# A change to a kernel

A Trainium2 kernel in raw Bass. Each change is traced through the code before it is run; then its result is given, and at the end why.

## The inputs

From the reference program:

~~~python
kernel_name = 'mk_seq_postln_d2_jaxref_r8_5e0c7b'
~~~

The reference program's inputs, by name, type and shape:

~~~text
L0_attn_x: float32 [4, 512, 256]
L0_attn_q_kernel: float32 [256, 256]
L0_attn_k_kernel: float32 [256, 64]
L0_attn_v_kernel: float32 [256, 64]
L0_attn_out_kernel: float32 [256, 256]
L0_ffn_w_gating: float32 [2, 256, 1024]
L0_ffn_w_linear: float32 [1024, 256]
L1_attn_Wq: float32 [256, 1024]
L1_attn_Wk: float32 [256, 1024]
L1_attn_Wv: float32 [256, 2048]
L1_attn_Wg: float32 [256, 2048]
L1_attn_Ws: float32 [256, 1024]
L1_attn_Wo: float32 [2048, 256]
L1_attn_g_norm_weight: float32 [128]
L1_ffn_SU_ug: float32 [256]
L1_ffn_SU_dp: float32 [1024]
L1_ffn_Wscale_ug: float32 [2048]
L1_ffn_Wscale_dp: float32 [256]
L1_ffn_W_up: float32 [1024, 256]
L1_ffn_W_gate: float32 [1024, 256]
L1_ffn_W_down: float32 [256, 1024]
~~~

## The kernel

This version passes the check below. Parts that the changes do not touch are left out, as marked.

~~~python
import numpy as np
import concourse.bass as bass
from concourse import mybir
from contextlib import ExitStack
BATCH, T, C = 4, 512, 256
TOK = 128
NCH = T // TOK
KT = C // 128
HEADS, KV, HD = 16, 4, 16
QK = C + KV * HD
QKV = C + 2 * KV * HD
FF = 1024
FT = FF // 128
H1, DK, DV = 16, 64, 128
PAIRS = H1 // 2
QKS, VG = 3 * 128, 4 * 128
LN_EPS, RMS_EPS, GNORM_EPS = 1e-5, 1e-6, 1e-5
CLAMP = 32.0
def build_program(nc, a, out, stop=4):
    f32, f16, bf16, f8 = mybir.dt.float32, mybir.dt.float16, mybir.dt.bfloat16, mybir.dt.float8e4
    i32, u16 = mybir.dt.int32, mybir.dt.uint16
    MAGIC = 1.5 * 2.0 ** 20
    ALU, ACT, AX = mybir.AluOpType, mybir.ActivationFunctionType, mybir.AxisListType
    ctx = ExitStack()
    with ctx:
        def sb(name, shape, dt=f32):
            return ctx.enter_context(nc.sbuf_tensor(name + "_sb", shape, dt))
        def sem(name):
            return ctx.enter_context(nc.semaphore(name))
        x = sb("x", [128, BATCH, NCH, C])
        ident = sb("ident", [128, 128])
        ident16 = sb("ident16", [128, 128], f16)
        identb = sb("identb", [128, 128], bf16)
        mask = sb("mask", [128, 128])
        half = sb("half", [128, 8])
        had = sb("had", [128, 2, 128])
        w_out1 = sb("w_out1", [128, H1, C])
        gnorm = sb("gnorm", [128, 1])
        xs = sb("xs", [128, NCH, C])
        res = sb("res", [128, NCH, C])
        bn = sb("bn", [128, NCH, 6])
        moments = sb("moments", [128, NCH, 2])
        ln_var = sb("ln_var", [128, NCH])
        ln_rstd = sb("ln_rstd", [128, NCH])
        A_WORDS, B_WORDS = 16384, 25700
        region_a = sb("region_a", [128, A_WORDS])
        region_b = sb("region_b", [128, B_WORDS])
        at = [0]
        def view(words, pattern=None, **kw):
            v = region_b[:, at[0]:at[0] + words]
            at[0] += words
            assert at[0] <= B_WORDS
            return v.rearrange(pattern, **kw) if pattern else v
        q4t = region_a[:, 0:8192].bitcast(f16).rearrange("p (b h t) -> p b h t", b=BATCH, h=8)
        kzt = region_a[:, 8192:16384].bitcast(f16).rearrange("p (b k z t) -> p b k z t", b=BATCH, k=KV, z=2)
        enc_all = view(BATCH * KV * NCH * 64, "p (u c n) -> p u c n", u=BATCH * KV, c=NCH)
# ... lines 57 to 70 left out
        v_now = view(NCH * 32, "p (c d) -> p c d", c=NCH)
# ... lines 72 to 77 left out
        at[0] = prep_at
        probs = view(4 * 2 * T, "p (s z t) -> p s z t", s=4, z=2)
        enc_sb = view(T)
        rden = view(16)
        w_magic = view(2048)
        at[0] = phase2_at
        enc_now = view(NCH * C, "p (c n) -> p c n", c=NCH)
        enc_t = view(KT * T, "p (k t) -> p k t", k=KT)
        x_e4 = view(NCH * C // 4).bitcast(f8)
        x_b16 = view(NCH * C // 2).bitcast(bf16).rearrange("p (c n) -> p c n", c=NCH)
        xt_b16 = view(KT * T // 2).bitcast(bf16).rearrange("p (k t) -> p k t", k=KT)
        gelu_g = view(T).bitcast(bf16).rearrange("p (s t) -> p s t", s=2)
        hid = view(FT * T // 2).bitcast(bf16)
        hid_magic = view(T).bitcast(bf16)
        hid_sum = view(2 * T)
        hid_r = view(FT * T // 2).bitcast(bf16)
        w_all = region_a[:, 0:KT * PAIRS * (QKS + VG)].rearrange("p (k a n) -> p k a n", k=KT, a=PAIRS)
# ... lines 95 to 99 left out
        w_now = view(KT * QKS, "p (k n) -> p k n", k=KT)
# ... lines 101 to 136 left out
        ps = ctx.enter_context(nc.psum_tensor("ps", [128, 8, 512], f32))
        names = """consts_loaded w0_loaded ident_cast
            xt0_loaded qkv_done ssq_done var_done rstd_done v_copied qn_done ropeparts_done rope_done
            hi_done lo_done q4t_placed kz_placed q4t_copied kzt_copied pads_done kz_zeroed
            v_staged scores_done exp_done probs_free enc_copied enc_turned rden_done enc_done
            ff0_loaded w_magic_ready w_sum_ready w_raw_used enc_staged enc0_turned enc0_t_ready out0_done
            res_ready bn_ready moments_ready ln_var_ready ln_rstd_ready ln_ready
            x_e4_ready x_b16_ready xb_turned xt_b16_ready gate0_done up0_done gelu_ready hid_ready
            exp2_ready magic_ready hid_sum_ready hid_r_ready down0_done
            w1_loaded gnorm_folded xs_staged x_turned xt_ready w_staged
            q_done k_done s_done vg_done q_ready k_ready s_clipped e_ready vg_read gate_ready
            a_done a_masked k_turned e_turned ktok_ready etok_ready csum_ready cinv_ready
            dv_done dk_done statek_ready statev_ready ok_done okn_ready ok_turned top_ready shifted_ready
            pv_ready total_ready pv_turned pc_ready b_done b_masked o_done ssq1_ready total2_ready var1_ready
            gain_ready og_ready og_turned ot_ready wo_done
            w2_loaded wu_done wu_scaled wd_done wd_stage x4_staged x4_turned xt4_ready gate1_done up1_done silu_ready
            hid1_ready down1_done out_stored""".split()
        S = {n: sem(n) for n in names}
        (consts_loaded, w0_loaded, ident_cast, xt0_loaded, qkv_done, ssq_done, var_done, rstd_done, v_copied,
         qn_done, ropeparts_done, rope_done, hi_done, lo_done, q4t_placed, kz_placed, q4t_copied, kzt_copied,
         pads_done, kz_zeroed, v_staged, scores_done, exp_done, probs_free, enc_copied, enc_turned, rden_done,
         enc_done, ff0_loaded, w_magic_ready, w_sum_ready, w_raw_used, enc_staged, enc0_turned, enc0_t_ready,
         out0_done, res_ready, bn_ready, moments_ready, ln_var_ready, ln_rstd_ready, ln_ready, x_e4_ready,
         x_b16_ready, xb_turned, xt_b16_ready, gate0_done, up0_done, gelu_ready, hid_ready, exp2_ready,
         magic_ready, hid_sum_ready, hid_r_ready, down0_done, w1_loaded, gnorm_folded, xs_staged, x_turned,
         xt_ready, w_staged, q_done, k_done, s_done, vg_done, q_ready, k_ready, s_clipped, e_ready, vg_read,
         gate_ready, a_done, a_masked, k_turned, e_turned, ktok_ready, etok_ready, csum_ready, cinv_ready,
         dv_done, dk_done, statek_ready, statev_ready, ok_done, okn_ready, ok_turned, top_ready,
         shifted_ready, pv_ready, total_ready, pv_turned, pc_ready, b_done, b_masked, o_done, ssq1_ready,
         total2_ready, var1_ready, gain_ready, og_ready, og_turned, ot_ready, wo_done, w2_loaded, wu_done,
         wu_scaled, wd_done, wd_stage, x4_staged, x4_turned, xt4_ready, gate1_done, up1_done, silu_ready,
         hid1_ready, down1_done, out_stored) = [S[n] for n in names]
        UNITS = BATCH * KV
        PAIRSTEPS = 2 * NCH
        def ln_power(pool, n):
            pool.wait_ge(ln_var_ready, n + 1)
            nc.gpsimd.tensor_tensor(ln_rstd[:, :], ln_var[:, :], half[:, 0:NCH], ALU.pow).then_inc(ln_rstd_ready, 1)
        def layer_norm(dve, n, dst):
            dve.wait_ge(res_ready, n + 1)
            for c in range(NCH):
                last = nc.vector.bn_stats(bn[:, c, :], res[:, c, :])
            last.then_inc(bn_ready, 1)
            dve.wait_ge(bn_ready, n + 1)
            for c in range(NCH):
                last = nc.vector.bn_aggr(moments[:, c, :], bn[:, c, :])
            last.then_inc(moments_ready, 1)
            dve.wait_ge(moments_ready, n + 1)
            nc.vector.tensor_scalar(ln_var[:, :].unsqueeze(2), moments[:, :, 1:2], LN_EPS, None, ALU.add).then_inc(ln_var_ready, 1)
            dve.wait_ge(ln_rstd_ready, n + 1)
            for c in range(NCH):
                last = nc.vector.tensor_scalar(dst[:, c, :], res[:, c, :], moments[:, c, 0:1], ln_rstd[:, c:c + 1],
                                               ALU.subtract, ALU.mult)
            last.then_inc(ln_ready, 1)
        block = ctx.enter_context(nc.Block())
        @block.sync
        def _(sp):
            for dst, src in ((w_qkv, a["w_qkv"]), (ident[:, :], a["ident"]),
                             (cos_t, a["cos"]), (sin_t, a["sin"])):
                sp.dma_start(dst, src).then_inc(w0_loaded, 16)
            with sp.Fori(0, BATCH) as b:
                sp.wait_ge(qkv_done, b * NCH)
                sp.dma_start(xt0, a["x_t"][b]).then_inc(xt0_loaded, 16)
            for dst, src in ((x[:, :, :, :], a["x"]), (mask[:, :], a["mask"]),
                             (w_out0, a["w_out0"]), (had[:, :, :], a["had"])):
                sp.dma_start(dst, src).then_inc(consts_loaded, 16)
            for n in range(3):
                if n:
                    sp.wait_ge(w_raw_used, n)
                sp.dma_start(w_raw, a["w_ff0"][n]).then_inc(ff0_loaded, 16)
            sp.wait_ge(enc_done, UNITS)
            for k in range(KT):
                sp.dma_start(w_all[:, k], a["w_all"][:, k]).then_inc(w1_loaded, 16)
            sp.dma_start(w_out1[:, :, :], a["w_out1"]).then_inc(w1_loaded, 16)
            sp.dma_start(gnorm[:, :], a["gnorm"]).then_inc(w1_loaded, 16)
            if stop == 3:
                sp.wait_ge(ln_ready, 3 * BATCH)
                sp.dma_start(out, x[:, :, :, :]).then_inc(out_stored, 16)
                sp.wait_ge(out_stored, 16)
            sp.wait_ge(wo_done, BATCH)
            for dst, src in ((wu_raw, a["w_ug"]), (wd_raw, a["w_down"]), (su_ug, a["su_ug"]), (su_dp, a["su_dp"]),
                             (ws_ug, a["ws_ug"]), (ws_dp, a["ws_dp"])):
                sp.dma_start(dst, src).then_inc(w2_loaded, 16)
            with sp.Fori(0, BATCH) as b:
                sp.wait_ge(ln_ready, 3 * BATCH + b + 1)
                sp.dma_start(out[:, bass.ds(b, 1)], x[:, bass.ds(b, 1)]).then_inc(out_stored, 16)
            sp.wait_ge(out_stored, 16 * BATCH)
            if stop == 2:
                sp.wait_ge(ln_ready, 2 * BATCH)
                sp.dma_start(out, x[:, :, :, :]).then_inc(out_stored, 16)
                sp.wait_ge(out_stored, 16)
        @block.gpsimd
        def _(pool):
            nc.gpsimd.memset(half[:, :], -0.5)
            nc.gpsimd.memset(v_all[:, :, :, :, 16:17], 1.0)
            nc.gpsimd.memset(v_all[:, :, :, :, 17:32], 0.0)
            nc.gpsimd.memset(kz, 0.0).then_inc(pads_done, 1)
            pool.wait_ge(pads_done, 1)
            nc.gpsimd.memset(v_now, 0.0).then_inc(probs_free, 2)
            pool.wait_ge(probs_free, 2)
            with pool.Fori(0, BATCH) as b:
                pool.wait_ge(var_done, b + 1)
                nc.gpsimd.tensor_tensor(rstd0, var0, half[:, :].rearrange("p (k c) -> p k c", k=2),
                                        ALU.pow).then_inc(rstd_done, 1)
            v_flat = v_all.rearrange("p b k c d -> p (b k) c d")
            with pool.Fori(0, UNITS) as u:
                pool.wait_ge(v_copied, BATCH)
                pool.wait_ge(probs_free, u * NCH + 2)
                nc.gpsimd.tensor_scalar(v_now, v_flat[:, bass.ds(u, 1)].rearrange("p a c d -> p (a c) d"), 1.0, None, ALU.mult).then_inc(v_staged, 1)
            pool.wait_ge(enc_done, UNITS)
            with pool.Fori(0, BATCH) as b:
                pool.wait_ge(enc0_turned, b)
                nc.gpsimd.tensor_scalar(enc_now.rearrange("p c (k n) -> p c k n", k=KV),
                                        enc_all[:, bass.ds(b * KV, KV)].rearrange("p k c n -> p c k n"),
                                        1.0, None, ALU.mult).then_inc(enc_staged, 1)
                for n in range(2):
                    ln_power(pool, b * 2 + n)
            pool.wait_ge(w1_loaded, 4 * 16)
            nc.gpsimd.tensor_scalar(w_out1[:, :, :], w_out1[:, :, :], gnorm[:, :], 0.5, ALU.mult,
                                    ALU.mult).then_inc(gnorm_folded, 1)
            pool.wait_ge(ln_ready, 2 * BATCH)
            nc.gpsimd.memset(qz[0], 0.0)
            nc.gpsimd.memset(qz[1], 0.0)
            nc.gpsimd.memset(pcz, 0.0).then_inc(pads_done, 1)
            with pool.Fori(0, BATCH) as b:
                pool.wait_ge(x_turned, b)
                nc.gpsimd.tensor_scalar(xs[:, :, :], x[:, bass.ds(b, 1)].rearrange("p a c n -> p (a c) n"), 1.0, None,
                                        ALU.mult).then_inc(xs_staged, 1)
                def stage_weights(it, p):
                    pool.wait_ge(s_done, it)
                    nc.gpsimd.tensor_scalar(w_now, w_all[:, :, bass.ds(p, 1), 0:QKS].rearrange("p k a n -> p k (a n)"),
                                            1.0, None, ALU.mult).then_inc(w_staged, 1)
                def gain_power(it):
                    pool.wait_ge(var1_ready, it + 1)
                    nc.gpsimd.tensor_tensor(gain, var1, half[:, :], ALU.pow).then_inc(gain_ready, 1)
                stage_weights(b * PAIRS, 0)
                with pool.Fori(0, PAIRS - 1) as p:
                    stage_weights(b * PAIRS + p + 1, p + 1)
                    gain_power(b * PAIRS + p)
                gain_power(b * PAIRS + (PAIRS - 1))
                ln_power(pool, 2 * BATCH + b)
            with pool.Fori(0, BATCH) as b:
                pool.wait_ge(down1_done, b)
                pool.wait_ge(res_ready, 3 * BATCH + b)
                pool.wait_ge(ln_ready, 3 * BATCH)
                nc.gpsimd.tensor_scalar(xs[:, :, :], x[:, bass.ds(b, 1)].rearrange("p a c n -> p (a c) n"), 1.0, None,
                                        ALU.mult).then_inc(x4_staged, 1)
                ln_power(pool, 3 * BATCH + b)
        @block.scalar
        def _(act):
            act.wait_ge(pads_done, 1)
            with act.Fori(0, BATCH) as b:
                for c in range(NCH):
# ... lines 289 to 316 left out
            with act.Fori(0, BATCH) as b:
                act.wait_ge(enc0_turned, b + 1)
                nc.scalar.copy(enc_t, ps[:, 0:2, :]).then_inc(enc0_t_ready, 1)
                act.wait_ge(xb_turned, b + 1)
                nc.scalar.copy(xt_b16.rearrange("p k t -> p (k t)"), ps[:, 0, :].bitcast(bf16)).then_inc(xt_b16_ready, 1)
                for m in range(FT):
                    act.wait_ge(gate0_done, b * FT + (m + 1))
                    act.wait_ge(hid_ready, b * FT + max(m - 1, 0))
                    nc.scalar.activation(gelu_g[:, m % 2], ps[:, 4 + 2 * (m % 2), :],
                                         ACT.Gelu_apprx_tanh).then_inc(gelu_ready, 1)
            act.wait_ge(pads_done, 2)
            def act_project(it, j):
                for step in act_project_steps(it, j):
                    step()
            def act_project_steps(it, j):
                def queries():
                    act.wait_ge(q_done, it + 1)
                    nc.scalar.activation(qz[j][0:64, 0, :], ps[0:64, 0, :], ACT.Copy, scale=DK ** -0.5)
                    nc.scalar.activation(qz[j][64:128, 1, :], ps[64:128, 0, :], ACT.Copy,
                                         scale=DK ** -0.5).then_inc(q_ready, 1)
                def gates():
                    act.wait_ge(s_clipped, it + 1)
                    nc.scalar.activation(et[j], clipped, ACT.Exp).then_inc(e_ready, 1)
                def values(c):
                    def f():
                        act.wait_ge(vg_done, it * NCH + (c + 1))
                        act.wait_ge(gate_ready, it * NCH + max(c - 1, 0))
                        nc.scalar.copy(v1[j][:, c, :], ps[:, (c + 1) % 2, 0:256])
                        nc.scalar.activation(tanh_g[:, c % 2], ps[:, (c + 1) % 2, 256:512], ACT.Tanh,
                                             scale=0.5).then_inc(vg_read, 1)
                    return f
# ... lines 348 to 387 left out
        def _(dve):
# ... lines 389 to 396 left out
            with dve.Fori(0, BATCH) as b:
# ... lines 398 to 417 left out
                dve.wait_ge(ropeparts_done, b + 1)
                nc.vector.tensor_tensor(rope_a, rope_a, rope_b, ALU.add).then_inc(rope_done, 1)
                dve.wait_ge(hi_done, b + 1)
                qv = rope_a[:, :, 0:C].rearrange("p c (h d) -> p c h d", d=HD)
# ... lines 422 to 431 left out
            for n, dst in enumerate((w_ff0[:, 0, :], w_ff0[:, 1, :], w_lin0.rearrange("p k n -> p (k n)"))):
# ... lines 433 to 435 left out
                nc.vector.tensor_scalar(w_magic.bitcast(i32), w_raw.bitcast(i32), 0x7F800000, None,
                                        ALU.bitwise_and).then_inc(w_magic_ready, 1)
                dve.wait_ge(w_magic_ready, 2 * n + 1)
                nc.vector.tensor_scalar(w_magic, w_magic, 2.0 ** -6, MAGIC, ALU.max, ALU.mult).then_inc(w_magic_ready, 1)
                dve.wait_ge(w_magic_ready, 2 * n + 2)
                nc.vector.tensor_tensor(w_sum, w_raw, w_magic, ALU.add).then_inc(w_sum_ready, 1)
                dve.wait_ge(w_sum_ready, n + 1)
                nc.vector.tensor_tensor(dst, w_sum, w_magic, ALU.subtract).then_inc(w_raw_used, 1)
            with dve.Fori(0, UNITS) as u:
                dve.wait_ge(probs_free, u * NCH + (NCH + 2))
# ... lines 446 to 451 left out
                nc.vector.tensor_tensor(enc_all[:, bass.ds(u, 1)].rearrange("p a c (g d) -> p (a c g) d", g=4),
                                        turned[:, :, :, 0:16].rearrange("p c g d -> p (c g) d"),
                                        rden.unsqueeze(2).to_broadcast([128, 16, 16]), ALU.mult).then_inc(enc_done, 1)
            dve.wait_ge(consts_loaded, 4 * 16)
            with dve.Fori(0, BATCH) as b:
                dve.wait_ge(out0_done, b + 1)
                dve.wait_ge(ln_ready, 2 * b)
                nc.vector.tensor_tensor(res[:, :, :], x[:, bass.ds(b, 1)].rearrange("p a c n -> p (a c) n"),
                                        ps[:, 2:4, :].rearrange("p s (c n) -> p (s c) n", c=2), ALU.add).then_inc(res_ready, 1)
                layer_norm(dve, 2 * b, xs)
                dve.wait_ge(ln_ready, 2 * b + 1)
                xs_flat = xs[:, :, :].rearrange("p c n -> p (c n)")
                nc.vector.tensor_copy(x_e4, xs_flat, saturate=False).then_inc(x_e4_ready, 1)
                dve.wait_ge(x_e4_ready, b + 1)
                nc.vector.tensor_copy(x_b16.rearrange("p c n -> p (c n)"), x_e4).then_inc(x_b16_ready, 1)
                for m in range(FT):
                    dve.wait_ge(gelu_ready, b * FT + (m + 1))
                    dve.wait_ge(up0_done, b * FT + (m + 1))
                    nc.vector.tensor_tensor(hid[:, m * T:(m + 1) * T], gelu_g[:, m % 2], ps[:, 5 + 2 * (m % 2), :],
                                            ALU.mult).then_inc(hid_ready, 1)
                    if m % 2:
                        w, n = slice((m - 1) * T, (m + 1) * T), b * (FT // 2) + m // 2
                        dve.wait_ge(hid_ready, b * FT + (m + 1))
                        nc.vector.tensor_scalar(hid_magic.bitcast(u16), hid[:, w].bitcast(u16), 0x7F80, None,
                                                ALU.bitwise_and).then_inc(exp2_ready, 1)
                        dve.wait_ge(exp2_ready, n + 1)
                        nc.vector.tensor_scalar(hid_magic, hid_magic, 2.0 ** -6, MAGIC, ALU.max,
                                                ALU.mult).then_inc(magic_ready, 1)
                        dve.wait_ge(magic_ready, n + 1)
                        nc.vector.tensor_tensor(hid_sum, hid[:, w], hid_magic, ALU.add).then_inc(hid_sum_ready, 1)
                        dve.wait_ge(hid_sum_ready, n + 1)
                        nc.vector.tensor_tensor(hid_r[:, w], hid_sum, hid_magic, ALU.subtract).then_inc(hid_r_ready, 1)
                dve.wait_ge(down0_done, b + 1)
                dve.wait_ge(ln_ready, 2 * b + 1)
                nc.vector.tensor_tensor(res[:, :, :], xs[:, :, :], ps[:, 2:4, :].rearrange("p s (c n) -> p (s c) n", c=2),
                                        ALU.add).then_inc(res_ready, 1)
                layer_norm(dve, 2 * b + 1, x[:, bass.ds(b, 1)].rearrange("p a c n -> p (a c) n"))
            dve.wait_ge(pads_done, 2)
            def dve_project_steps(it, j):
                def keys():
                    dve.wait_ge(k_done, it + 1)
                    nc.vector.tensor_copy(kt_[j], ps[:, 1, :]).then_inc(k_ready, 1)
                def clip():
                    dve.wait_ge(s_done, it + 1)
                    dve.wait_ge(e_ready, it)
                    nc.vector.tensor_scalar(clipped, ps[:, 0, :], CLAMP, -CLAMP, ALU.min, ALU.max).then_inc(s_clipped, 1)
                def gate(c):
                    def f():
                        dve.wait_ge(vg_read, it * NCH + (c + 1))
                        nc.vector.scalar_tensor_tensor(gs[j][:, c, :], tanh_g[:, c % 2], 1.0, ps[:, (c + 1) % 2, 256:512],
                                                       ALU.add, ALU.mult).then_inc(gate_ready, 1)
                    return f
                return [keys, clip] + [gate(c) for c in range(NCH)]
            mask_all = mask[:, :].unsqueeze(1).to_broadcast([128, 2 * NCH, TOK])
            def dve_pair(it, j, nxt):
                dve.wait_ge(a_done, it + 1)
                nc.vector.tensor_tensor(am.rearrange("p c h t -> p (c h) t"),
                                        ps[:, 2:4, :].rearrange("p s (a t) -> p (s a) t", t=TOK), mask_all,
                                        ALU.mult).then_inc(a_masked, 1)
                dve.wait_ge(e_turned, it + 1)
                nc.vector.tensor_copy(etok.rearrange("p c n -> p (c n)"), ps[:, 5, :]).then_inc(etok_ready, 1)
# ... lines 513 to 617 left out
        def _(pe):
# ... lines 619 to 648 left out
            def scores(u, k):
                sc, j = k // 2, k % 2
                for z in range(2):
                    last = nc.tensor.matmul(ps[:, 2 * (k % 2) + z, :], kzf[:, bass.ds(u * 1024 + (z * T + sc * TOK), TOK)],
                                            q4f[:, bass.ds(u * 1024 + j * T, T)], start=True, stop=True)
                last.then_inc(scores_done, 1)
            def unit(u, last_unit):
                for sc in range(NCH):
# ... lines 657 to 662 left out
                    if sc == 0:
                        pe.wait_ge(v_staged, u + 1)
                        pe.wait_ge(enc_copied, u)
                    for g in range(4):
# ... lines 667 to 670 left out
                pe.wait_ge(enc_copied, u + 1)
                pe.wait_ge(enc_done, u)
                for c in range(NCH):
                    last = nc.tensor.transpose(ps[:, 5, c * TOK:(c + 1) * TOK], enc_sb[:, c * TOK:(c + 1) * TOK], ident[:, :])
# ... lines 675 to 677 left out
            with pe.Fori(0, UNITS - 1) as u:
                unit(u, False)
            unit(UNITS - 1, True)
            pe.wait_ge(consts_loaded, 4 * 16)
            pe.wait_ge(w_raw_used, 3)
            with pe.Fori(0, BATCH) as b:
                pe.wait_ge(enc_staged, b + 1)
                pe.wait_ge(xt_b16_ready, b)
                for k in range(KT):
                    for c in range(NCH):
                        last = nc.tensor.transpose(ps[:, k, c * TOK:(c + 1) * TOK], enc_now[:, c, k * 128:(k + 1) * 128],
                                                   ident[:, :])
                last.then_inc(enc0_turned, 1)
                pe.wait_ge(enc0_t_ready, b + 1)
                pe.wait_ge(res_ready, 2 * b)
                for c in range(NCH):
                    for k in range(KT):
                        last = nc.tensor.matmul(ps[:, 2 + c // 2, (c % 2) * C:(c % 2 + 1) * C],
                                                enc_t[:, k, c * TOK:(c + 1) * TOK], w_out0[:, k, :],
                                                start=(k == 0), stop=(k == KT - 1))
                last.then_inc(out0_done, 1)
                pe.wait_ge(x_b16_ready, b + 1)
                for k in range(KT):
                    for c in range(NCH):
                        last = nc.tensor.transpose(ps[:, 0, :].bitcast(bf16)[:, k * T + c * TOK:k * T + (c + 1) * TOK],
                                                   x_b16[:, c, k * 128:(k + 1) * 128], identb[:, :])
                last.then_inc(xb_turned, 1)
                pe.wait_ge(xt_b16_ready, b + 1)
                for m in range(FT):
                    pe.wait_ge(hid_ready, b * FT + max(m - 1, 0))
                    for g, done in ((0, gate0_done), (1, up0_done)):
                        for k in range(KT):
# ... lines 710 to 712 left out
                        last.then_inc(done, 1)
                pe.wait_ge(hid_r_ready, (b + 1) * (FT // 2))
                for c in range(NCH):
                    for k in range(FT):
                        last = nc.tensor.matmul(ps[:, 2 + c // 2, (c % 2) * C:(c % 2 + 1) * C],
                                                hid_r[:, k * T + c * TOK:k * T + (c + 1) * TOK], w_lin0[:, k, :],
                                                start=(k == 0), stop=(k == FT - 1))
                last.then_inc(down0_done, 1)
            pe.wait_ge(pads_done, 2)
            pe.wait_ge(w1_loaded, 4 * 16)
            def pe_project_steps(it, p, j):
                def project(bank, n, free, done):
                    def f():
                        free()
                        if n == 0:
                            pe.wait_ge(w_staged, it + 1)
                        for k in range(KT):
                            last = nc.tensor.matmul(ps[:, bank, :], w_now[:, k, n * 128:(n + 1) * 128], xt[:, k, :],
                                                    start=(k == 0), stop=(k == KT - 1))
                        last.then_inc(done, 1)
                    return f
                def values(c):
                    def f():
                        if c == 0:
                            pe.wait_ge(k_ready, it + 1)
                        elif c == 1:
                            pe.wait_ge(s_clipped, it + 1)
                        else:
                            pe.wait_ge(gate_ready, it * NCH + (c - 1))
                        for k in range(KT):
                            last = nc.tensor.matmul(ps[:, (c + 1) % 2, :], xt[:, k, c * TOK:(c + 1) * TOK],
                                                    w_all[:, k, bass.ds(p, 1), QKS:].rearrange("p a n -> p (a n)"),
                                                    start=(k == 0), stop=(k == KT - 1))
                        last.then_inc(vg_done, 1)
                    return f
                return [project(0, 0, lambda: pe.wait_ge(gate_ready, it * NCH), q_done),
                        project(1, 1, lambda: None, k_done),
                        project(0, 2, lambda: pe.wait_ge(q_ready, it + 1), s_done)] + [values(c) for c in range(NCH)]
            def pe_pair(it, j, nxt):
                pe.wait_ge(k_ready, it + 1)
                pe.wait_ge(q_ready, it + 1)
                pe.wait_ge(b_masked, it)
                for c in range(NCH):
                    w = slice(c * TOK, (c + 1) * TOK)
                    last = nc.tensor.matmul(ps[:, 2 + c // 2, (c % 2) * 256:(c % 2 + 1) * 256], kt_[j][:, w], qz[j][:, :, w],
                                            start=True, stop=True)
                last.then_inc(a_done, 1)
                pe.wait_ge(ot_ready, it)
                pe.wait_ge(e_ready, it + 1)
                for c in range(3):
                    last = nc.tensor.transpose(ps[:, 4, c * 128:(c + 1) * 128], kt_[j][:, c * TOK:(c + 1) * TOK], ident[:, :])
                last.then_inc(k_turned, 1)
                for c in range(NCH):
                    last = nc.tensor.transpose(ps[:, 5, c * 128:(c + 1) * 128], et[j][:, c * TOK:(c + 1) * TOK], ident[:, :])
                last.then_inc(e_turned, 1)
                if nxt:
                    nxt[0]()
                    nxt[1]()
                pe.wait_ge(etok_ready, it + 1)
                pe.wait_ge(ktok_ready, it + 1)
                pe.wait_ge(vg_read, it * NCH + NCH)
                pe.wait_ge(og_ready, it)
# ... lines 775 to 787 left out
                for c in range(NCH):
                    for h in range(2):
# ... lines 790 to 793 left out
                        last = nc.tensor.matmul(ps[m, 4, w], etok[:, c, m], am[:, c, h, :], start=(c == 0), stop=True)
                last.then_inc(ok_done, 1)
                if nxt:
                    nxt[2]()
                    nxt[3]()
                pe.wait_ge(okn_ready, it + 1)
                for c in range(NCH):
                    w = slice(c * TOK, (c + 1) * TOK)
                    last = nc.tensor.transpose(ps[:, 5, w], okn[:, w], ident[:, :])
                last.then_inc(ok_turned, 1)
                if nxt:
                    nxt[4]()
# ... lines 806 to 815 left out
                last.then_inc(b_done, 1)
                pe.wait_ge(statev_ready, it * 3 + 3)
                pe.wait_ge(b_masked, it + 1)
                for c in range(NCH):
# ... lines 820 to 829 left out
                pe.wait_ge(og_ready, it + 1)
                for h in range(2):
                    for c in range(NCH):
                        last = nc.tensor.transpose(ps[:, 4 + h, c * TOK:(c + 1) * TOK], og[:, c, h, :], ident[:, :])
                last.then_inc(og_turned, 1)
            with pe.Fori(0, BATCH) as b:
                pe.wait_ge(xs_staged, b + 1)
                for k in range(KT):
                    for c in range(NCH):
                        last = nc.tensor.transpose(ps[:, k, c * TOK:(c + 1) * TOK], xs[:, c, k * 128:(k + 1) * 128], ident[:, :])
                last.then_inc(x_turned, 1)
                pe.wait_ge(xt_ready, b + 1)
                for step in pe_project_steps(b * PAIRS, 0, 0):
                    step()
# ... lines 844 to 847 left out
                pe_pair(b * PAIRS + (PAIRS - 1), 1, None)
                pe.wait_ge(ot_ready, (b + 1) * PAIRS)
                pe.wait_ge(gnorm_folded, 1)
                for c in range(NCH):
                    for h in range(H1):
# ... lines 853 to 856 left out
            pe.wait_ge(w2_loaded, 6 * 16)
            pe.wait_ge(ln_ready, 3 * BATCH)
            for j in range(KT):
                for n in range(4):
# ... lines 861 to 865 left out
            for n in range(4):
                last = nc.tensor.matmul(ps[:, n, :], had[:, 0, :], wd_raw[:, 2 * n:2 * n + 2, :], start=True, stop=True)
            last.then_inc(wd_done, 1)
            pe.wait_ge(wu_scaled, 2)
            pe.wait_ge(wd_stage, 1)
            with pe.Fori(0, BATCH) as b:
                pe.wait_ge(x4_staged, b + 1)
                for k in range(KT):
                    for c in range(NCH):
                        last = nc.tensor.transpose(ps[:, k, c * TOK:(c + 1) * TOK], xs[:, c, k * 128:(k + 1) * 128], ident[:, :])
                last.then_inc(x4_turned, 1)
                pe.wait_ge(xt4_ready, b + 1)
                for m in range(FT):
                    pe.wait_ge(hid1_ready, b * FT + max(m - 1, 0))
                    for g, done in ((1, gate1_done), (0, up1_done)):
                        for k in range(KT):
# ... lines 882 to 887 left out
                for c in range(NCH):
                    for k in range(FT):
                        last = nc.tensor.matmul(ps[:, 2 + c // 2, (c % 2) * C:(c % 2 + 1) * C],
                                                hid1[:, k, c * TOK:(c + 1) * TOK], w_dn[:, k, :],
                                                start=(k == 0), stop=(k == FT - 1))
                last.then_inc(down1_done, 1)
def kernel(**inputs):
    import concourse.bacc as bacc
# ... lines 896 to 898 left out
    def rows(m):
        return np.ascontiguousarray(m.reshape(-1, 128, m.shape[-1]).transpose(1, 0, 2))
    def columns(v):
        return np.ascontiguousarray(v.reshape(-1, 128).T)
# ... lines 903 to 934 left out
    for n, v in a.items():
        v = np.ascontiguousarray(v)
        arrays[f"in_{n}"] = v
        views[n] = nc.dram_tensor(f"in_{n}", v.shape, mybir.dt.from_np(v.dtype), kind="ExternalInput").ap()
    out = nc.dram_tensor("out_x", (128, BATCH, NCH, C), mybir.dt.float32, kind="ExternalOutput").ap()
# ... lines 940 to 943 left out
~~~

## The check

Each version is built for the chip and then run in the instruction-level simulator with its race detector on. The run must end, and the outputs must be finite and agree with the reference within bounds. A version can fail by a data race, a semaphore race, a deadlock, NaN or inf, wrong values, a read of memory that it has not written, or a refusal by the build. The simulator fills memory that was never written with NaN and refuses most reads of bytes that still belong to an earlier tile.

## Change 1, to the kernel above

~~~diff
--- before.py
+++ after.py
@@ -16,7 +16,7 @@
 QKS, VG = 3 * 128, 4 * 128
 LN_EPS, RMS_EPS, GNORM_EPS = 1e-5, 1e-6, 1e-5
 CLAMP = 32.0
-def build_program(nc, a, out, stop=4):
+def build_program(nc, a, out):
     f32, f16, bf16, f8 = mybir.dt.float32, mybir.dt.float16, mybir.dt.bfloat16, mybir.dt.float8e4
     i32, u16 = mybir.dt.int32, mybir.dt.uint16
     MAGIC = 1.5 * 2.0 ** 20
@@ -32,6 +32,7 @@
         ident16 = sb("ident16", [128, 128], f16)
         identb = sb("identb", [128, 128], bf16)
         mask = sb("mask", [128, 128])
+        zeros = sb("zeros", [128, NCH * 32])
         half = sb("half", [128, 8])
         had = sb("had", [128, 2, 128])
         w_out1 = sb("w_out1", [128, H1, C])
@@ -42,7 +43,7 @@
         moments = sb("moments", [128, NCH, 2])
         ln_var = sb("ln_var", [128, NCH])
         ln_rstd = sb("ln_rstd", [128, NCH])
-        A_WORDS, B_WORDS = 16384, 25700
+        A_WORDS, B_WORDS = 16384, 25650
         region_a = sb("region_a", [128, A_WORDS])
         region_b = sb("region_b", [128, B_WORDS])
         at = [0]
@@ -83,7 +84,8 @@
         at[0] = phase2_at
         enc_now = view(NCH * C, "p (c n) -> p c n", c=NCH)
         enc_t = view(KT * T, "p (k t) -> p k t", k=KT)
-        x_e4 = view(NCH * C // 4).bitcast(f8)
+        x_magic = view(NCH * C)
+        x_sum = view(NCH * C)
         x_b16 = view(NCH * C // 2).bitcast(bf16).rearrange("p (c n) -> p c n", c=NCH)
         xt_b16 = view(KT * T // 2).bitcast(bf16).rearrange("p (k t) -> p k t", k=KT)
         gelu_g = view(T).bitcast(bf16).rearrange("p (s t) -> p s t", s=2)
@@ -141,7 +143,7 @@
             v_staged scores_done exp_done probs_free enc_copied enc_turned rden_done enc_done
             ff0_loaded w_magic_ready w_sum_ready w_raw_used enc_staged enc0_turned enc0_t_ready out0_done
             res_ready bn_ready moments_ready ln_var_ready ln_rstd_ready ln_ready
-            x_e4_ready x_b16_ready xb_turned xt_b16_ready gate0_done up0_done gelu_ready hid_ready
+            x_magic_ready x_sum_ready x_b16_ready xb_turned xt_b16_ready gate0_done up0_done gelu_ready hid_ready
             exp2_ready magic_ready hid_sum_ready hid_r_ready down0_done
             w1_loaded gnorm_folded xs_staged x_turned xt_ready w_staged
             q_done k_done s_done vg_done q_ready k_ready s_clipped e_ready vg_read gate_ready
@@ -156,12 +158,12 @@
          qn_done, ropeparts_done, rope_done, hi_done, lo_done, q4t_placed, kz_placed, q4t_copied, kzt_copied,
          pads_done, kz_zeroed, v_staged, scores_done, exp_done, probs_free, enc_copied, enc_turned, rden_done,
          enc_done, ff0_loaded, w_magic_ready, w_sum_ready, w_raw_used, enc_staged, enc0_turned, enc0_t_ready,
-         out0_done, res_ready, bn_ready, moments_ready, ln_var_ready, ln_rstd_ready, ln_ready, x_e4_ready,
-         x_b16_ready, xb_turned, xt_b16_ready, gate0_done, up0_done, gelu_ready, hid_ready, exp2_ready,
-         magic_ready, hid_sum_ready, hid_r_ready, down0_done, w1_loaded, gnorm_folded, xs_staged, x_turned,
-         xt_ready, w_staged, q_done, k_done, s_done, vg_done, q_ready, k_ready, s_clipped, e_ready, vg_read,
-         gate_ready, a_done, a_masked, k_turned, e_turned, ktok_ready, etok_ready, csum_ready, cinv_ready,
-         dv_done, dk_done, statek_ready, statev_ready, ok_done, okn_ready, ok_turned, top_ready,
+         out0_done, res_ready, bn_ready, moments_ready, ln_var_ready, ln_rstd_ready, ln_ready, x_magic_ready,
+         x_sum_ready, x_b16_ready, xb_turned, xt_b16_ready, gate0_done, up0_done, gelu_ready, hid_ready,
+         exp2_ready, magic_ready, hid_sum_ready, hid_r_ready, down0_done, w1_loaded, gnorm_folded, xs_staged,
+         x_turned, xt_ready, w_staged, q_done, k_done, s_done, vg_done, q_ready, k_ready, s_clipped, e_ready,
+         vg_read, gate_ready, a_done, a_masked, k_turned, e_turned, ktok_ready, etok_ready, csum_ready,
+         cinv_ready, dv_done, dk_done, statek_ready, statev_ready, ok_done, okn_ready, ok_turned, top_ready,
          shifted_ready, pv_ready, total_ready, pv_turned, pc_ready, b_done, b_masked, o_done, ssq1_ready,
          total2_ready, var1_ready, gain_ready, og_ready, og_turned, ot_ready, wo_done, w2_loaded, wu_done,
          wu_scaled, wd_done, wd_stage, x4_staged, x4_turned, xt4_ready, gate1_done, up1_done, silu_ready,
@@ -177,6 +179,7 @@
                 last = nc.vector.bn_stats(bn[:, c, :], res[:, c, :])
             last.then_inc(bn_ready, 1)
             dve.wait_ge(bn_ready, n + 1)
+            dve.wait_ge(pads_done, 1)
             for c in range(NCH):
                 last = nc.vector.bn_aggr(moments[:, c, :], bn[:, c, :])
             last.then_inc(moments_ready, 1)
@@ -208,25 +211,36 @@
                 sp.dma_start(w_all[:, k], a["w_all"][:, k]).then_inc(w1_loaded, 16)
             sp.dma_start(w_out1[:, :, :], a["w_out1"]).then_inc(w1_loaded, 16)
             sp.dma_start(gnorm[:, :], a["gnorm"]).then_inc(w1_loaded, 16)
-            if stop == 3:
-                sp.wait_ge(ln_ready, 3 * BATCH)
-                sp.dma_start(out, x[:, :, :, :]).then_inc(out_stored, 16)
-                sp.wait_ge(out_stored, 16)
+            with sp.Fori(0, BATCH) as b:
+                sp.wait_ge(enc0_turned, b)
+                for k in range(KV):
+                    sp.dma_start(enc_now[:, :, k * 64:(k + 1) * 64],
+                                 enc_all[:, bass.ds(b * KV + k, 1)].rearrange("p k c n -> p (k c) n")).then_inc(enc_staged, 16)
+            sp.wait_ge(ln_ready, 2 * BATCH)
+            with sp.Fori(0, BATCH) as b:
+                sp.wait_ge(x_turned, b)
+                sp.dma_start(xs[:, :, :].rearrange("p c n -> p (c n)"),
+                             x[:, bass.ds(b, 1)].rearrange("p a c n -> p (a c n)")).then_inc(xs_staged, 16)
+                with sp.Fori(0, PAIRS) as p:
+                    sp.wait_ge(s_done, b * PAIRS + p)
+                    sp.dma_start(w_now, w_all[:, :, bass.ds(p, 1), 0:QKS].rearrange("p k a n -> p k (a n)")
+                                 ).then_inc(w_staged, 16)
             sp.wait_ge(wo_done, BATCH)
             for dst, src in ((wu_raw, a["w_ug"]), (wd_raw, a["w_down"]), (su_ug, a["su_ug"]), (su_dp, a["su_dp"]),
                              (ws_ug, a["ws_ug"]), (ws_dp, a["ws_dp"])):
                 sp.dma_start(dst, src).then_inc(w2_loaded, 16)
+            sp.wait_ge(ln_ready, 3 * BATCH)
             with sp.Fori(0, BATCH) as b:
+                sp.wait_ge(res_ready, 3 * BATCH + b)
+                sp.dma_start(xs[:, :, :].rearrange("p c n -> p (c n)"),
+                             x[:, bass.ds(b, 1)].rearrange("p a c n -> p (a c n)")).then_inc(x4_staged, 16)
                 sp.wait_ge(ln_ready, 3 * BATCH + b + 1)
                 sp.dma_start(out[:, bass.ds(b, 1)], x[:, bass.ds(b, 1)]).then_inc(out_stored, 16)
             sp.wait_ge(out_stored, 16 * BATCH)
-            if stop == 2:
-                sp.wait_ge(ln_ready, 2 * BATCH)
-                sp.dma_start(out, x[:, :, :, :]).then_inc(out_stored, 16)
-                sp.wait_ge(out_stored, 16)
         @block.gpsimd
         def _(pool):
             nc.gpsimd.memset(half[:, :], -0.5)
+            nc.gpsimd.memset(zeros[:, :], 0.0)
             nc.gpsimd.memset(v_all[:, :, :, :, 16:17], 1.0)
             nc.gpsimd.memset(v_all[:, :, :, :, 17:32], 0.0)
             nc.gpsimd.memset(kz, 0.0).then_inc(pads_done, 1)
@@ -241,13 +255,9 @@
             with pool.Fori(0, UNITS) as u:
                 pool.wait_ge(v_copied, BATCH)
                 pool.wait_ge(probs_free, u * NCH + 2)
-                nc.gpsimd.tensor_scalar(v_now, v_flat[:, bass.ds(u, 1)].rearrange("p a c d -> p (a c) d"), 1.0, None, ALU.mult).then_inc(v_staged, 1)
-            pool.wait_ge(enc_done, UNITS)
+                nc.gpsimd.tensor_tensor(v_now, v_flat[:, bass.ds(u, 1)].rearrange("p a c d -> p (a c) d"),
+                                        zeros[:, :].rearrange("p (c d) -> p c d", c=NCH), ALU.add).then_inc(v_staged, 1)
             with pool.Fori(0, BATCH) as b:
-                pool.wait_ge(enc0_turned, b)
-                nc.gpsimd.tensor_scalar(enc_now.rearrange("p c (k n) -> p c k n", k=KV),
-                                        enc_all[:, bass.ds(b * KV, KV)].rearrange("p k c n -> p c k n"),
-                                        1.0, None, ALU.mult).then_inc(enc_staged, 1)
                 for n in range(2):
                     ln_power(pool, b * 2 + n)
             pool.wait_ge(w1_loaded, 4 * 16)
@@ -258,28 +268,13 @@
             nc.gpsimd.memset(qz[1], 0.0)
             nc.gpsimd.memset(pcz, 0.0).then_inc(pads_done, 1)
             with pool.Fori(0, BATCH) as b:
-                pool.wait_ge(x_turned, b)
-                nc.gpsimd.tensor_scalar(xs[:, :, :], x[:, bass.ds(b, 1)].rearrange("p a c n -> p (a c) n"), 1.0, None,
-                                        ALU.mult).then_inc(xs_staged, 1)
-                def stage_weights(it, p):
-                    pool.wait_ge(s_done, it)
-                    nc.gpsimd.tensor_scalar(w_now, w_all[:, :, bass.ds(p, 1), 0:QKS].rearrange("p k a n -> p k (a n)"),
-                                            1.0, None, ALU.mult).then_inc(w_staged, 1)
                 def gain_power(it):
                     pool.wait_ge(var1_ready, it + 1)
                     nc.gpsimd.tensor_tensor(gain, var1, half[:, :], ALU.pow).then_inc(gain_ready, 1)
-                stage_weights(b * PAIRS, 0)
-                with pool.Fori(0, PAIRS - 1) as p:
-                    stage_weights(b * PAIRS + p + 1, p + 1)
+                with pool.Fori(0, PAIRS) as p:
                     gain_power(b * PAIRS + p)
-                gain_power(b * PAIRS + (PAIRS - 1))
                 ln_power(pool, 2 * BATCH + b)
             with pool.Fori(0, BATCH) as b:
-                pool.wait_ge(down1_done, b)
-                pool.wait_ge(res_ready, 3 * BATCH + b)
-                pool.wait_ge(ln_ready, 3 * BATCH)
-                nc.gpsimd.tensor_scalar(xs[:, :, :], x[:, bass.ds(b, 1)].rearrange("p a c n -> p (a c) n"), 1.0, None,
-                                        ALU.mult).then_inc(x4_staged, 1)
                 ln_power(pool, 3 * BATCH + b)
         @block.scalar
         def _(act):
@@ -461,9 +456,15 @@
                 layer_norm(dve, 2 * b, xs)
                 dve.wait_ge(ln_ready, 2 * b + 1)
                 xs_flat = xs[:, :, :].rearrange("p c n -> p (c n)")
-                nc.vector.tensor_copy(x_e4, xs_flat, saturate=False).then_inc(x_e4_ready, 1)
-                dve.wait_ge(x_e4_ready, b + 1)
-                nc.vector.tensor_copy(x_b16.rearrange("p c n -> p (c n)"), x_e4).then_inc(x_b16_ready, 1)
+                nc.vector.tensor_scalar(x_magic.bitcast(i32), xs_flat.bitcast(i32), 0x7F800000, None,
+                                        ALU.bitwise_and).then_inc(x_magic_ready, 1)
+                dve.wait_ge(x_magic_ready, 2 * b + 1)
+                nc.vector.tensor_scalar(x_magic, x_magic, 2.0 ** -6, MAGIC, ALU.max, ALU.mult).then_inc(x_magic_ready, 1)
+                dve.wait_ge(x_magic_ready, 2 * b + 2)
+                nc.vector.tensor_tensor(x_sum, xs_flat, x_magic, ALU.add).then_inc(x_sum_ready, 1)
+                dve.wait_ge(x_sum_ready, b + 1)
+                nc.vector.tensor_tensor(x_b16.rearrange("p c n -> p (c n)"), x_sum, x_magic,
+                                        ALU.subtract).then_inc(x_b16_ready, 1)
                 for m in range(FT):
                     dve.wait_ge(gelu_ready, b * FT + (m + 1))
                     dve.wait_ge(up0_done, b * FT + (m + 1))
@@ -681,7 +682,7 @@
             pe.wait_ge(consts_loaded, 4 * 16)
             pe.wait_ge(w_raw_used, 3)
             with pe.Fori(0, BATCH) as b:
-                pe.wait_ge(enc_staged, b + 1)
+                pe.wait_ge(enc_staged, b * (16 * KV) + 16 * KV)
                 pe.wait_ge(xt_b16_ready, b)
                 for k in range(KT):
                     for c in range(NCH):
@@ -725,7 +726,7 @@
                     def f():
                         free()
                         if n == 0:
-                            pe.wait_ge(w_staged, it + 1)
+                            pe.wait_ge(w_staged, it * 16 + 16)
                         for k in range(KT):
                             last = nc.tensor.matmul(ps[:, bank, :], w_now[:, k, n * 128:(n + 1) * 128], xt[:, k, :],
                                                     start=(k == 0), stop=(k == KT - 1))
@@ -833,7 +834,7 @@
                         last = nc.tensor.transpose(ps[:, 4 + h, c * TOK:(c + 1) * TOK], og[:, c, h, :], ident[:, :])
                 last.then_inc(og_turned, 1)
             with pe.Fori(0, BATCH) as b:
-                pe.wait_ge(xs_staged, b + 1)
+                pe.wait_ge(xs_staged, b * 16 + 16)
                 for k in range(KT):
                     for c in range(NCH):
                         last = nc.tensor.transpose(ps[:, k, c * TOK:(c + 1) * TOK], xs[:, c, k * 128:(k + 1) * 128], ident[:, :])
@@ -869,7 +870,7 @@
             pe.wait_ge(wu_scaled, 2)
             pe.wait_ge(wd_stage, 1)
             with pe.Fori(0, BATCH) as b:
-                pe.wait_ge(x4_staged, b + 1)
+                pe.wait_ge(x4_staged, b * 16 + 16)
                 for k in range(KT):
                     for c in range(NCH):
                         last = nc.tensor.transpose(ps[:, k, c * TOK:(c + 1) * TOK], xs[:, c, k * 128:(k + 1) * 128], ident[:, :])
~~~

### Trace

1. Hunks in the diff's order.
- The `stop` argument goes.
- `zeros` [128,128] f32 is added, and `B_WORDS` falls from 25700 to 25650.
- `x_e4` (256 words) gives way to `x_magic` and `x_sum` (1024 words each).
- `x_e4_ready` gives way to `x_magic_ready` and `x_sum_ready`.
- `layer_norm` gains a wait on `pads_done`.
- SP gains DMA loops that fill `enc_now`, `xs` and `w_now`, and `xs` again in the last phase.
- Pool gains the `zeros` memset, stages `v_now` by an add, and loses four copies with their waits.
- DVE rounds `xs` by magic numbers.
- PE waits on `enc_staged`, `w_staged`, `xs_staged` and `x4_staged` in units of 16.

2. Does SBUF still fit? The words per partition outside the regions were 4096 + 128 + 64 + 64 + 128 + 8 + 256 + 4096 + 1 + 1024 + 1024 + 24 + 8 + 4 + 4 = 10929. With 16384 + 25700 that is 53013 words, or 212052 bytes. The new total is 53013 + 128 - 50 = 53091 words, or 212364 bytes. The usable space is about 208 KiB, or about 212,800 bytes, so about 450 bytes remain; rounding `gnorm`, `ln_var` and `ln_rstd` to 32 bytes costs 60.

3. Does region B hold the grown phase? The printed phase-2 views sum to 1024 + 1024 + 1024 + 1024 + 512 + 512 + 512 + 2048 + 512 + 1024 + 2048 = 11264 words after `phase2_at`. The value of `phase2_at` and the later views are partly left out, so the `view` assertion cannot be evaluated. Nothing printed breaks it.

4. `zeros` is written by Pool before the `kz` memset, whose increment Pool awaits with `pool.wait_ge(pads_done, 1)`. Each Pool core also serves the same partitions in both instructions. The add takes [128,4,32] from `v_flat` at one u, `zeros` viewed as [128,4,32], and writes `v_now` of that shape, all in SBUF. The waits `v_copied >= 4` and `probs_free >= 4u + 2` remain. Adding zero keeps the values.

5. Is the new `pads_done >= 1` in `layer_norm` ambiguous? The first increment is the `kz` memset's; the second comes later on Pool. The wait is met by the first alone, and Pool reaches that memset with no wait before it, so there is no cycle.

6. DVE rounding, b=0: the mask result gives `x_magic_ready` 1, awaited as `2 * b + 1`; the scale gives 2, awaited as `2 * b + 2`; the sum gives `x_sum_ready` 1, awaited as b + 1. For b=3 the values are 7, 8 and 4. The sum sits near 1.5·2^(e+20), where the fp32 spacing is 2^(e-3), so three mantissa bits remain, with a floor at 2^-6, as in an fp8e4 cast. The result fits bf16. Reuse of `x_magic` at b+1 comes after `down0_done` b+1, and PE had waited on `x_b16_ready` b+1, so the earlier reads are complete.

7. Encoder staging: SP has passed `sp.wait_ge(enc_done, UNITS)`, so `enc_all` is whole. For b=0 four DMAs add 64, and PE waits for 0·64 + 64. For b=1 the DMAs wait for `enc0_turned` 1, which follows that PE wait, and PE needs 128; b=3 needs 256. Only full totals are used, and no DMA of a later batch can fill an earlier count. Destination [128,4,64] matches source [128,(1·4),64]. The four column blocks do not overlap.

8. `xs` staging: `xs_staged` rises to 16, 32, 48, 64 as PE waits. `x_turned >= b` protects PE's reads. The lost ordering is larger: Pool formerly reached batch b after `ln_power` of the previous batch. SP now writes `xs` for b=1 after `s_done` 7, while pair 7 of batch 0 still runs. Would DVE read `xs` there for the residual? The phase-3 residual line is left out, so this is set aside without a finding.

9. `w_now` counts: for it=0 the wait `s_done >= 0` is free, and PE waits for 16. For it=1 SP waits `s_done >= 1`, after the third projection read `w_now`; PE waits for 32. For it=31 the values are 31 and 512. The destination is therefore protected against overwriting, and one `w_now` DMA at a time is in flight.

10. What protects the source of that DMA? The writer is `sp.dma_start(w_all[:, k], a["w_all"][:, k]).then_inc(w1_loaded, 16)`, issued by SP. The old reader was on Pool behind `pool.wait_ge(w1_loaded, 4 * 16)`. The new reader, on SP, has no `w1_loaded` wait. Its waits at b=0, p=0 are `enc0_turned` up to 3, `ln_ready >= 8`, `x_turned >= 0` and `s_done >= 0`.

11. Does one of these imply `w1_loaded >= 64` indirectly? `ln_ready` 8 comes from DVE's phase-2 loop. That loop depends on Pool's `ln_power` n=0..7, which precedes Pool's own `w1_loaded` wait, and on PE's phase-2 loop, which precedes PE's `w1_loaded` wait. ACT's phase-2 loop waits only on PE and DVE semaphores. None of these chains holds a wait on `w1_loaded`. From it=1 the wait `s_done >= 1` does carry it, because PE passed `w1_loaded` first, so only the first transfer has no `w1_loaded` wait behind it.

12. Could sharing SP's queue order the two? The Trainium skill's page "DMA: Bandwidth & Descriptors" says a DMA that reads what an earlier DMA wrote can see stale data even on one queue, and that only the completion semaphore orders them. The write of `w_all` and the first read into `w_now` are thus not ordered by the queue alone. The time gap is long, so the numbers would probably be right, but a detector that demands an ordering edge reports it.

13. Last phase: SP waits `ln_ready >= 12`, then `res_ready >= 12 + b`, before writing `xs`. The dropped `down1_done >= b` would be implied where the residual add follows that projection; those DVE lines are left out. The sum 16(b+1) for `x4_staged` matches PE. The output DMA follows `ln_ready` 13 + b. SP reaches `wo_done` only after issuing all 32 weight transfers, which PE needs, so no cycle appears.

14. Weighing: counts, shapes, rounding and space close on what is printed. The `w_all` load against the first `w_now` transfer, with no `w1_loaded` wait between, is present on every schedule. The uncertainty is whether the detector takes same-queue DMAs as ordered, and what the hidden residual reads. The forecast is a data race at the first `w_now` DMA.

Verdict before the run: it fails with a data race (chance of passing: 40 in 100).

### Result

The version passed the check.

## Why change 1 passed

A near version was refused by the build:

~~~text
AssertionError: matmul: the stationary operand (lhsT) lowers to [[25650, 128], [256, 2], [1, 64]], which must be a [K, M] pattern with exactly one free dimension (got 3 dims including the partition dim); slice or rearrange lhsT so its free dims merge (the compiler back end: "RHS AP can only have one free dimension")
  line 940, in kernel: build_program(nc, views, out)
  line 617, in build_program: @block.tensor
  line 688, in _: last = nc.tensor.transpose(ps[:, k, c * TOK:(c + 1) * TOK], enc_now[:, 2 * k:2 * k + 2, c, :],
~~~

From that version to this one:

~~~diff
--- before.py
+++ after.py
@@ -83,5 +83,5 @@
         w_magic = view(2048)
         at[0] = phase2_at
-        enc_now = view(NCH * C, "p (k c n) -> p k c n", k=KV, c=NCH)
+        enc_now = view(NCH * C, "p (c n) -> p c n", c=NCH)
         enc_t = view(KT * T, "p (k t) -> p k t", k=KT)
         x_magic = view(NCH * C)
@@ -214,6 +214,7 @@
             with sp.Fori(0, BATCH) as b:
                 sp.wait_ge(enc0_turned, b)
-                sp.dma_start(enc_now.rearrange("p k c n -> p (k c n)"),
-                             enc_all[:, bass.ds(b * KV, KV)].rearrange("p k c n -> p (k c n)")).then_inc(enc_staged, 16)
+                for k in range(KV):
+                    sp.dma_start(enc_now[:, :, k * 64:(k + 1) * 64],
+                                 enc_all[:, bass.ds(b * KV + k, 1)].rearrange("p k c n -> p (k c) n")).then_inc(enc_staged, 16)
             sp.wait_ge(ln_ready, 2 * BATCH)
             with sp.Fori(0, BATCH) as b:
@@ -682,9 +683,9 @@
             pe.wait_ge(w_raw_used, 3)
             with pe.Fori(0, BATCH) as b:
-                pe.wait_ge(enc_staged, b * 16 + 16)
+                pe.wait_ge(enc_staged, b * (16 * KV) + 16 * KV)
                 pe.wait_ge(xt_b16_ready, b)
                 for k in range(KT):
                     for c in range(NCH):
-                        last = nc.tensor.transpose(ps[:, k, c * TOK:(c + 1) * TOK], enc_now[:, 2 * k:2 * k + 2, c, :],
+                        last = nc.tensor.transpose(ps[:, k, c * TOK:(c + 1) * TOK], enc_now[:, c, k * 128:(k + 1) * 128],
                                                    ident[:, :])
                 last.then_inc(enc0_turned, 1)
~~~

The tightest place is the new encoder staging. SP's DMAs must turn `enc_all`, kept per head group, into rows that PE can load as weights. The view `enc_now = view(NCH * C, "p (c n) -> p c n", c=NCH)` keeps `n` contiguous, so `enc_now[:, c, k * 128:(k + 1) * 128]` has one free dimension.

The near version stored `p (k c n)` and gave PE `enc_now[:, 2 * k:2 * k + 2, c, :]`. Its two groups lie 256 words apart with 64 used, so they cannot merge: `[[25650, 128], [256, 2], [1, 64]]`. The rule comes from the message: lhsT must be "a [K, M] pattern with exactly one free dimension".

This version regroups during the copy. Four DMAs fill columns `k * 64:(k + 1) * 64`, and PE waits for `b * (16 * KV) + 16 * KV`, the full 64 per batch. `enc0_turned` holds back the next batch's overwrite.

The first `w_now` DMA still has no printed wait on `w1_loaded`. The run reported nothing there. Likely the later `enc_now` DMAs on the same queue carry the order: PE waits for their full `enc_staged` count, and SP then waits for `enc0_turned`; no message says so. The DMA page says the same queue does not order them, but also that a DMA engine's semaphore increment lands after every earlier write from that engine (the chip was not run).

The trace in hindsight. Steps 12 and 14 went wrong. Step 12 took the missing `w1_loaded` wait for a missing order: "a detector that demands an ordering edge reports it". That this detector demands one was assumed; step 14 named the doubt and still forecast a data race. The printed code gives no detector rule, so nothing in it established a report. The missing `w1_loaded` wait itself is correctly read and stands in the version that passed.

Step 7 matched DMA shapes and counts but never checked the PE operand `enc_now[:, c, k * 128:(k + 1) * 128]`. The view's `p c n` order would have closed that at once.

Step 8 understates the overlap. `s_done` 7 is reached by pair 6's third projection, which `nxt[2]()` issues inside the preceding pair, so SP may write the next `xs` before pairs 5, 6 and 7 are done, not only during pair 7. The sums 53091 words, 212364 bytes and 11264 words recount correctly.

To carry over. When staging moves to DMA, check that the staged layout gives each PE stationary operand one free dimension. Judge a DMA that reads an earlier DMA's output by the completion semaphores that its engine has waited for, directly or through another engine: the earlier DMA's own, or that of a later DMA on the same queue and DMA engines.
